# A change to a kernel

A Trainium2 kernel in raw Bass. Each change is traced through the code before it is run; then its result is given, and at the end why.

## The inputs

From the reference program:

~~~python
kernel_name = 'mk_gnn_resnorm_d4_gnn_r32_29bca6'
~~~

The reference program's inputs, by name, type and shape:

~~~text
x: float32 [3125, 128]
src: int32 [100000]
dst: int32 [100000]
edge_attr_32: float32 [100000, 32]
edge_attr_64: float32 [100000, 64]
edge_weight: float32 [100000]
L0_gnn_msg_w1: float32 [320, 128]
L0_gnn_msg_b1: float32 [128]
L0_gnn_ln1_g: float32 [128]
L0_gnn_ln1_b: float32 [128]
L0_gnn_msg_w2: float32 [128, 128]
L0_gnn_msg_b2: float32 [128]
L0_gnn_upd_w1: float32 [256, 128]
L0_gnn_upd_b1: float32 [128]
L0_gnn_ln2_g: float32 [128]
L0_gnn_ln2_b: float32 [128]
L0_gnn_upd_w2: float32 [128, 128]
L0_gnn_upd_b2: float32 [128]
L1_gnn_beta: float32 [1]
L1_gnn_eps: float32 [1]
L2_gnn_W1: float32 [160, 256]
L2_gnn_b1: float32 [256]
L2_gnn_g1: float32 [256]
L2_gnn_be1: float32 [256]
L2_gnn_W2: float32 [256, 128]
L2_gnn_b2: float32 [128]
L2_gnn_Wu: float32 [256, 128]
L2_gnn_bu: float32 [128]
L2_gnn_gu: float32 [128]
L2_gnn_beu: float32 [128]
L3_gnn_W: float32 [128, 256]
L3_gnn_b: float32 [128]
~~~

## The kernel

This version passes the check below. Parts that the changes do not touch are left out, as marked.

~~~python
import concourse.bass as bass
from concourse import mybir
from contextlib import ExitStack
from dataclasses import dataclass
from typing import Callable
P = 128
N = 3125
NBLK = 25
NPAD = NBLK * P
DUMMY = NPAD - 1
E = 100000
NCH = 784
EP = NCH * P
CB = 4
C2 = 2 * CB
C4 = 4 * CB
NBAT = NCH // CB
NG = NBAT // 2
GE = 2 * CB * P
TR = NPAD + P
# ... lines 21 to 23 left out
MID = 1600
# ... lines 25 to 28 left out
MAGIC = float(0x5f3759df)
EPS = 1e-5
# ... lines 31 to 36 stand in the diff
I32 = mybir.dt.int32
ALU = mybir.AluOpType
ACT = mybir.ActivationFunctionType
AX = mybir.AxisListType.X
class Signal:
    def __init__(self, sems, first, each):
        self.sems, self.first, self.each = sems, first, each
    def of(self, b):
        return self.sems[b % len(self.sems)]
    def at(self, b):
        n = len(self.sems)
        return self.first[b % n] + self.each * (b // n + 1)
class Signals:
    def __init__(self, nc, ctx):
        self.nc, self.ctx, self.sems, self.count = nc, ctx, {}, {}
    def one(self, name):
        return self.ctx.enter_context(self.nc.semaphore(name))
    def take(self, name, turns, n=1, each=1):
# ... lines 55 to 63 left out
class Count:
    def __init__(self, sem):
        self.sem, self.n = sem, 0
    def up(self):
        self.n += 1
        return 1
class Halves:
    def __init__(self, e, own):
        self.e, self.own, self.done = e, own, [None, None]
    def start(self, h, sem, n):
        self.done[h] = (sem, n)
    def one(self, h, fn, says=None):
        if self.done[h]:
            self.e.wait_ge(*self.done[h])
        ins = fn(slice(*HALF[h]))
        if says is None:
            ins.then_inc(self.own.sem, self.own.up())
            self.done[h] = (self.own.sem, self.own.n)
        else:
            ins.then_inc(says.of(h), 1)
            self.done[h] = (says.of(h), says.at(h))
# ... lines 85 to 93 left out
        self.t, self.words, self.at, self.top = t, words, 0, words
    def reset(self):
        self.at, self.top = 0, self.words
# ... lines 97 to 99 left out
    def get(self, *shape, dt=F32):
        n = 1
        for s in shape:
            n *= s
        w = n if dt not in (BF16, F16) else (n + 1) // 2
        w = (w + 7) // 8 * 8
        assert self.at + w <= self.top, (self.at, w)
        v = self.t[:, self.at:self.at + w]
        self.at += w
        if dt != F32:
            v = v.bitcast(dt)
        v = v[:, 0:n]
        if len(shape) == 2:
            v = v.rearrange("p (a b) -> p a b", b=shape[1])
        if len(shape) == 3:
            v = v.rearrange("p (a b c) -> p a b c", b=shape[1], c=shape[2])
        return v
def row(v, n):
    return v.rearrange("(a n) -> a n", a=1).to_broadcast([P, n])
def grow(v, g):
    return row(v[g * GE:(g + 1) * GE], GE)
def bc(v, n=NBLK):
    return v.unsqueeze(1).to_broadcast([P, n, v.shape[1]])
def bf(v, f=P):
    return v.unsqueeze(2).to_broadcast([P, v.shape[1], f])
# ... lines 125 to 127 left out
    return bass.IndirectOffsetOnAxis(ap=ap, axis=0)
# ... lines 129 to 140 left out
def build(nc, A, out):
    with ExitStack() as ctx:
        S = Signals(nc, ctx)
        one, take = S.one, S.take
        def sb(name, shape, dt=F32):
            return ctx.enter_context(nc.sbuf_tensor(name, [P] + shape, dt))
# ... lines 147 to 149 left out
        arena = Arena(sb("arena", [AW]), AW)
        PS = ctx.enter_context(nc.psum_tensor("PS", [P, 4096], F32))
        def bank(i, n=512):
# ... lines 153 to 155 left out
        iotaf = sb("iotaf", [P])
        pcol = sb("pcol", [1])
# ... lines 158 to 165 left out
        loF = sb("loF", [NCH])
        hiF = sb("hiF", [NCH])
        idxG = sb("idxG", [NCH], I32)
        wcol = sb("wcol", [NG])
# ... lines 170 to 181 left out
        small = sb("small", [16, NBLK])
        W1ab = sb("W1ab", [2 * P])
        We = sb("We", [2 * P])
        cols = sb("cols", [8])
# ... lines 186 to 197 left out
        dH = dram("dH", (EP,), F16)
# ... lines 199 to 206 left out
        T0 = dram("T0", (TR, 2 * P))
# ... lines 208 to 217 left out
        own = Count(one("s_own"))
        s_meet = one("s_meet")
        met = [0]
        def new_stage():
# ... lines 222 to 224 left out
            def meet(e, says=None, said=False):
                if not said:
                    (e.drain() if says is None else says()).then_inc(s_meet, 1)
# ... lines 228 to 231 left out
        def center(e, w, n, parts, c, says=None):
            e.tensor_reduce(small[0:parts, 6, c:c + 1], w, AX, ALU.add).then_inc(own.sem, own.up())
            e.wait_ge(own.sem, own.n)
            e.tensor_scalar(small[0:parts, 7, c:c + 1], small[0:parts, 6, c:c + 1], 1.0 / n, None,
                            ALU.mult).then_inc(own.sem, own.up())
            e.wait_ge(own.sem, own.n)
            ins = e.tensor_scalar(w, w, small[0:parts, 7, c:c + 1], None, ALU.subtract)
            if says is None:
                ins.then_inc(own.sem, own.up())
                e.wait_ge(own.sem, own.n)
            else:
                ins.then_inc(says, 1)
# ... lines 244 to 256 left out
        s_const, s_samp, s_table, s_dF = [one(n) for n in ("s_const", "s_samp", "s_table", "s_dF")]
        early = {}
        def edge_lists():
# ... lines 260 to 280 left out
            d0B, rel, out_w = arena.get(NG), arena.get(NG, 8), arena.get(NG, 8)
# ... lines 282 to 301 left out
            ld_w, ld_first, ld_d, ld_m, st = [take(n, t, 1, 16) for n, t in (
# ... lines 303 to 305 left out
            by_pe = {n: k + 1 for k, n in enumerate(("total", "owp"))}
# ... lines 307 to 364 left out
            def sort_dve(e):
                col = keyI.bitcast(F32)
                e.wait_ge(counted.of(0), counted.at(NBLK - KD - 1))
                e.tensor_scalar(keyI, dI, 17, 0x40000000, ALU.logical_shift_left, ALU.bitwise_or
                                ).then_inc(f_own.sem, f_own.up())
# ... lines 370 to 374 left out
                for w in range(NW):
                    e.wait_ge(f_k, 16 * (w + 1))
                    with e.Fori(0, NCH) as j:
                        e.tensor_scalar(jk, keys, col[:, bass.ds(j, 1)], 0.0, ALU.is_lt, ALU.add,
                                        accum_out=rk[:, bass.ds(j, 1)]).then_inc(f_loop, 1)
# ... lines 380 to 392 left out
                for q in range(NQ):
# ... lines 394 to 396 left out
                    e.tensor_copy(O[q % 2][0:FW, :], PS[0:FW, 0:J * P]).then_inc(f_o.of(0), 1)
# ... lines 398 to 403 left out
                e.tensor_copy(dstF[:, 448:784], PS[:, 1536:1872]).then_inc(f_first.of(0), 1)
                e.wait_ge(f_col.of(0), f_col.at(1))
                e.tensor_copy(sampB, PS[:, 3072:3856]).then_inc(f_own.sem, f_own.up())
                e.wait_ge(f_own.sem, f_own.n)
                dve_count(e, range(NBLK), junk[0], f_own)
                e.tensor_scalar(small[:, 0, KD:NBLK], small[:, 0, KD:NBLK], 2.0, -float(NCH), ALU.mult, ALU.add
                                ).then_inc(f_own.sem, f_own.up())
                e.wait_ge(f_own.sem, f_own.n)
            def sort_pe(e):
# ... lines 413 to 429 left out
                e.matmul(PS[:, 3584:3856], onesF[0:1, :], dstF[0:1, 512:784], start=True, stop=True).then_inc(f_col.of(0), 1)
# ... lines 431 to 442 left out
            def sp(e):
# ... lines 444 to 449 left out
                e.dma_start(dI, per_edge(A["dst"][1:EP + 1])).then_inc(ld_d.of(0), 16)
                e.dma_start(dP, per_edge(A["dst"][0:EP])).then_inc(ld_d.of(0), 16)
# ... lines 452 to 459 stand in the diff
                e.dma_start(cols[:, 0:1], A["L0_gnn_ln1_g"].rearrange("(n a) -> n a", a=1)).then_inc(ld_m.of(0), 16)
# ... lines 461 to 467 stand in the diff
                e.dma_start(stored[:, a:b, :], big[:, a:b, :]).then_inc(s_table, 16)
# ... lines 469 to 478 left out
                e.dma_start(per_edge(dH), dHt).then_inc(st.of(0), 16)
# ... lines 480 to 482 left out
                e.wait_ge(st.of(0), st.at(5))
# ... lines 484 to 490 stand in the diff
                    e.wait_ge(ld_x.of(h), ld_x.at(h))
# ... lines 492 to 497 left out
                    if g == 7:
                        e.wait_ge(s_dve, by_dve["part"])
                        e.matmul(PS[:, 3584:3585], onesF[:, :], kt[:, 0:1], start=True, stop=True).then_inc(s_pe, 1)
# ... lines 501 to 503 left out
                e.matmul(PS[:, 4000:4001], onesF[:, :], small[:, 13, 0:1], start=True, stop=True).then_inc(s_pe, 1)
            def dve_count(e, blocks, out, done):
                for b in blocks:
                    e.tensor_scalar(out, sampB, nodeid[:, b:b + 1], 0.0, ALU.is_le, ALU.add,
                                    accum_out=small[:, 0, b:b + 1]).then_inc(done.sem, done.up())
                    e.wait_ge(done.sem, done.n)
            def dve(e):
# ... lines 511 to 517 stand in the diff
                e.tensor_copy(sampB, sampI).then_inc(s_dve, 1)
                e.wait_ge(s_dve, by_dve["first"])
                dve_count(e, range(5), junk[1], own)
                e.wait_ge(ld_d.of(0), ld_d.at(1))
                e.tensor_copy(dFt, dI)
                e.tensor_copy(dPf, dP).then_inc(own.sem, own.up())
                e.wait_ge(own.sem, own.n)
                e.tensor_tensor(kb, dPf, dFt, ALU.is_gt).then_inc(own.sem, own.up())
                e.wait_ge(own.sem, own.n)
                e.tensor_reduce(kt[:, 0:1], kb, AX, ALU.add).then_inc(s_dve, 1)
                dve_count(e, range(5, KD), junk[1], own)
                e.wait_ge(ld_m.of(0), ld_m.at(10))
# ... lines 530 to 537 stand in the diff
                e.tensor_scalar(dHt, dFt, -float(MID), None, ALU.add)
                e.tensor_scalar(wI, wI, beta[:, 0:1], None, ALU.mult).then_inc(s_dve, 1)
                e.tensor_tensor(kt, dFt, dPf, ALU.is_equal).then_inc(own.sem, own.up())
# ... lines 541 to 544 left out
                e.tensor_copy(d0B, sampB.rearrange("p (g c) -> p g c", c=8)[:, :, 0]).then_inc(own.sem, own.up())
                e.wait_ge(own.sem, own.n)
# ... lines 547 to 553 stand in the diff
                e.scalar_tensor_tensor(out=rl, in0=dstF, scalar=-float(DUMMY), in1=fl, op0=ALU.add,
                                       op1=ALU.mult).then_inc(s_dve, 1)
# ... lines 556 to 564 stand in the diff
                e.wait_ge(own.sem, own.n)
                e.tensor_copy(loF[:, :], loI)
                e.tensor_copy(hiF[:, :], hiI)
                e.tensor_scalar(eF[:, :], eF[:, :], beta[:, 0:1], None, ALU.mult)
                e.wait_ge(s_pe, by_pe["owp"])
                e.tensor_copy(flag[:, 0:1], PS[:, 4000:4001])
                e.wait_ge(counted.of(0), counted.at(NBLK - KD - 1))
                e.tensor_scalar(small[:, 2, 0:KD], small[:, 0, 0:KD], -1.0, 0.0, ALU.add, ALU.max)
                e.tensor_scalar(small[:, 2, KD:NBLK], small[:, 0, KD:NBLK], 0.5, float(NCH // 2 - 1), ALU.mult, ALU.add
                                ).then_inc(own.sem, own.up())
                e.wait_ge(own.sem, own.n)
                e.tensor_scalar(small[:, 2, KD:NBLK], small[:, 2, KD:NBLK], 0.0, None, ALU.max
                                ).then_inc(own.sem, own.up())
# ... lines 578 to 584 left out
            def act(e):
                e.wait_ge(s_dve, by_dve["first"])
# ... lines 587 to 591 left out
                    e.activation(flat(big)[:, b0 * 2 * P:(b0 + n) * 2 * P], bank(g % 7, n * 2 * P), ACT.Copy
                                 ).then_inc(te.of(0), 1)
# ... lines 594 to 599 stand in the diff
                e.iota(iotaf[:, :], [[1, P]], base=0, channel_multiplier=0,
                       allow_small_or_imprecise_dtypes=True).then_inc(s_const, 1)
                e.iota(pcol[:, :], [[0, 1]], base=NPAD, channel_multiplier=1,
# ... lines 603 to 609 stand in the diff
                                pattern=[[-1, P]], channel_multiplier=1).then_inc(s_const, 1)
                e.memset(zrow[:, :], 0.0).then_inc(s_const, 1)
                e.memset(onep[:, :], 0.0).then_inc(s_const, 1)
                e.memset(arena.t[:, AW - NPAD:AW], 0.0).then_inc(s_const, 1)
# ... lines 614 to 619 left out
        def edge_rows(e, n0, n, t, c0, sem):
            src = A["ea64T"] if n == 64 else A["ea32T"]
            with e.If(unsorted["sp"] > 0):
                e.dma_start(t, eTs[n0:n0 + n, c0:c0 + GE]).then_inc(sem, 16)
            with e.Else():
                e.dma_start(t, src[:, c0:c0 + GE]).then_inc(sem, 16)
        class Spread:
            def __init__(self, M, n):
                self.M, self.n = M, n
                self.by_pe = [M * j + M - 1 for j in range(n)]
                self.pick_of = {b: j for j, b in enumerate(self.by_pe)}
                self.by_pool = [b for b in range(NBAT) if b not in self.pick_of]
# ... lines 632 to 643 stand in the diff
            def of_group(self, g):
                for b in (2 * g, 2 * g + 1):
# ... lines 646 to 654 stand in the diff
                e.wait_ge(O_.of(0), O_.at(b))
                if s >= 2:
# ... lines 657 to 674 left out
            def dve_count(self, e, g):
# ... lines 676 to 684 stand in the diff
                    before = 14 * s + 4 * (q - 1) + 2 + h if q else 14 * (s - 1) + 12 + h
                    e.wait_ge(self.step.of(0), self.step.at(before))
                w = min(self.W2, self.ng * self.W - q * self.W2)
                for c in range(CB):
                    k = CB * self.by_pe[2 * s + h] + c
# ... lines 690 to 697 stand in the diff
                e.wait_ge(self.oh.of(0), self.oh.at(8 * s + j // 2 * 2 + h))
                if u < 2:
                    e.wait_ge(self.c3.of(0), self.c3.at(2 * s + h))
                if h == 0 and 7 * s + j >= 1:
                    e.wait_ge(self.flushed.of(0), self.flushed.at(7 * s + j - 1))
                for c in range(CB):
                    for k in range(3):
                        ins = e.matmul(self.acc, self.parts[s % 2][h][:, k, c * P:(c + 1) * P],
# ... lines 706 to 714 stand in the diff
                    e.wait_ge(zeroed.of(0), zeroed.at(2 * KT - 1))
                e.wait_ge(self.step.of(0), self.step.at(14 * s + 2 * j + 1))
                a = flat(accT)[:, j * self.W:(j + 1) * self.W]
                e.tensor_tensor(a, a, self.acc, ALU.add).then_inc(self.flushed.of(0), 1)
        def L0_edges():
            meet = new_stage()
            NR = 8
# ... lines 722 to 728 stand in the diff
            sR = [arena.get(GE, dt=F16) for _ in range(2)]
# ... lines 730 to 737 stand in the diff
            Ob, R2 = [r[:, 0:CB, :] for r in OR], [r[:, CB:C2, :] for r in OR]
            Sm = [arena.get(CB, P) for _ in range(6)]
            Vm = [arena.get(CB, P) for _ in range(2)]
            ja = arena.get(C2, P, dt=BF16)
# ... lines 742 to 749 left out
            cs = [arena.get(C2) for _ in range(4)]
            psL = PS[:, 3984:3984 + C2]
            two = [arena.get(CB, dt=I32) for _ in range(2)]
            mg = [arena.get(C2) for _ in range(4)]
# ... lines 754 to 759 stand in the diff
            DX = arena.get(C2 + 1, NBLK)
            psC = PS[:, 0:1024]
            zz = bank(7, 50 * C2).rearrange("p (c t n) -> p c t n", t=2, n=NBLK)
            gs = take("gs", NBAT, NR, 16 * CB)
            gx = take("gx", NBAT, 1, 16 * C2)
            ld_e, ld_s, ld_w, ld_d = [take(n, NG, 2, 16) for n in ("le", "ls", "lw", "ld")]
            ld_k, ld_t = [take(n, NG, 2, c) for n, c in (("lk", 16), ("lt", 32))]
            so = take("so", NBAT, 2, 16)
            tab = take("tb", CB * len(pk.by_pool), KT, 16)
            ok, C, t_, S1, V, S2, S3, sq, ex, OTd, D, Da = [take(n, NBAT) for n in (
                "ok", "C", "t", "S1", "V", "S2", "S3", "sq", "ex", "OT", "D", "Da")]
# ... lines 771 to 773 left out
            A1, RHd, dm, DXd, mul, red = [take(n, k * NG) for n, k in (
# ... lines 775 to 781 stand in the diff
            sub = [xn[:, b, :] for b in range(NBLK)]
            def sp_rows(e, g):
                if g >= 2:
                    e.wait_ge(C.of(0), C.at(2 * g - 3))
                edge_rows(e, 0, 64, eT[g % 2][0:64, :], g * GE, ld_e.of(g))
                if g >= 2:
                    e.wait_ge(S1.of(0), S1.at(2 * g - 3))
# ... lines 789 to 798 stand in the diff
                e.dma_start(wR[g % 2], grow(wF, g)).then_inc(ld_w.of(g), 16)
            def sp_keep(e, g):
                if g >= 2:
                    e.wait_ge(scan.of(0), scan.at(2 * g - 3))
                e.dma_start(kR[g % 2], grow(keepR, g)).then_inc(ld_k.of(g), 16)
            def sp_node_counts(e):
                e.wait_ge(node.of(0), node.at(0))
                e.dma_start(ubR[0:1].rearrange("(a b) -> a b", a=1), onep[0:1, 0:1]).then_inc(s_ub, 16)
                with nc.allow_non_contiguous_dma(reason="3200 counts, once"):
                    e.dma_start(ubR[1:NPAD + 1].rearrange("(b p) -> p b", p=P), small[:, 4, :],
                                allow_slow_non_contiguous=True).then_inc(s_ub, 16)
            def sp_node_counts_back(e):
                e.wait_ge(s_ub, 32)
                with nc.allow_non_contiguous_dma(reason="3200 counts, once"):
                    e.dma_start(small[:, 5, :], ubR[0:NPAD].rearrange("(b p) -> p b", p=P),
                                allow_slow_non_contiguous=True).then_inc(s_ub, 16)
# ... lines 815 to 821 stand in the diff
                e.dma_start(H[b * CB * P:(b + 1) * CB * P, :].rearrange("(p c) f -> p c f", p=P), bc(zrow[:, 0:P], CB)
                            ).then_inc(st_none.of(0), 16)
            def sp_nodes_ahead(e):
# ... lines 825 to 832 left out
                for i, n in ((4, "L0_gnn_msg_b2"), (5, "L0_gnn_ln2_g"), (6, "L0_gnn_ln2_b")):
                    e.dma_start(cols[:, i:i + 1], A[n].rearrange("(n a) -> n a", a=1)).then_inc(st_none.of(0), 16)
# ... lines 835 to 885 left out
            def pe_C(e, b):
                g, h0 = b // 2, b % 2 * CB * P
                if b % 2 == 0:
                    e.wait_ge(ld_e.of(g), ld_e.at(g))
                    e.wait_ge(ld_t.of(g), ld_t.at(g))
                e.wait_ge(OTd.of(0), OTd.at(b))
# ... lines 892 to 901 stand in the diff
                for c in range(C2):
# ... lines 903 to 905 left out
            def pe_Z(e, g):
# ... lines 907 to 912 left out
                for c in range(C2):
                    ins = e.matmul(bank(7)[:, c * 50:(c + 1) * 50], OL[:, c, :],
                                   RH[:, c, :, :].rearrange("p a b -> p (a b)"), start=True, stop=True)
# ... lines 916 to 922 stand in the diff
                ins.then_inc(Z.of(0), 1)
# ... lines 924 to 929 left out
            def pe(e):
                meet(e)
                for i in range(NBAT + 10):
                    if 0 <= i - 6 < NBAT:
# ... lines 934 to 946 stand in the diff
                e.wait_ge(C.of(0), C.at(b))
                t = flat(Gs[b % NR])
                e.tensor_tensor(t, t, psC, ALU.add).then_inc(t_.of(0), 1)
            def dve_mul(e, b):
                g = b // 2
                ds, dsn = DS[g % 2], DS[(g + 1) % 2]
                e.wait_ge(DXd.of(0), DXd.at(g))
                e.tensor_tensor(ds[:, 0:C2, :], DX[:, 0:C2, :], zz[:, :, 1, :], ALU.mult)
                e.tensor_tensor(ds[:, C2, :], DX[:, C2, :], ds[:, C2, :], ALU.mult).then_inc(mul.of(0), 1)
                e.wait_ge(mul.of(0), mul.at(g))
                e.tensor_reduce(dsn[:, C2, :], ds.rearrange("p s n -> p n s"), AX, ALU.add).then_inc(red.of(0), 1)
            def dve_S1(e, b):
                g, h0 = b // 2, b % 2 * CB * P
# ... lines 960 to 973 left out
            def dve_dm(e, b):
                g = b // 2
                d, dn = DM[g % 2], DM[(g + 1) % 2]
                e.tensor_scalar(d[:, 0:C2, :], zz[:, :, 1, :], 0.5, -BIG, ALU.is_lt, ALU.mult).then_inc(dm.of(0), 1)
                e.wait_ge(dm.of(0), dm.at(4 * g))
                e.tensor_tensor(d[:, 0:C2, :], d[:, 0:C2, :], zz[:, :, 0, :], ALU.add).then_inc(dm.of(0), 1)
                e.wait_ge(dm.of(0), dm.at(4 * g + 1))
                e.tensor_reduce(dn[:, C2, :], d.rearrange("p s n -> p n s"), AX, ALU.max).then_inc(dm.of(0), 1)
                e.wait_ge(dm.of(0), dm.at(4 * g + 2))
                e.tensor_tensor(DX, d, bc(dn[:, C2, :], C2 + 1), ALU.subtract).then_inc(dm.of(0), 1)
# ... lines 984 to 993 left out
            def dve_S2(e, b):
                g, h0 = b // 2, b % 2 * CB * P
# ... lines 996 to 1002 left out
                for k in range(RS + 1):
                    if rooted and k >= 1:
                        dve_rs(e, b - 1, k)
                    if k % 3 == 0:
                        c = k // 3
                        ins = e.tensor_tensor_reduce(Vm[b % 2][:, c, :], Vm[b % 2][:, c, :],
                                                     wR[g % 2][:, h0 + c * P:h0 + (c + 1) * P], 1.0, -BIG,
# ... lines 1010 to 1013 left out
                if b in pk.turn_of:
                    e.scalar_tensor_tensor(out=mF[b % 2], in0=cn[b % 8], scalar=float(EP) / MASK,
                                           in1=srcF[:, CB * b:CB * b + CB], op0=ALU.mult, op1=ALU.add)
                e.tensor_scalar(mm[b % 4], mg[g % 4][:, o:o + CB], -1.0, None, ALU.mult).then_inc(S3.of(0), 1)
            def dve_D(e, b):
                g, o = b // 2, b % 2 * C2
                e.wait_ge(rs.of(0), rs.at(g * (RS + 1) + RS))
                t = Gs[b % NR].rearrange("p c (h f) -> p (c h) f", h=2)
                for k in range(C2 - ND):
                    ins = e.tensor_scalar(t[:, k, :], t[:, k, :], rst[g % 3][:, o + k:o + k + 1], None, ALU.mult)
                ins.then_inc(D.of(0), 1)
            def dve_A(e, b):
# ... lines 1026 to 1048 stand in the diff
                e.tensor_scalar(iA[b % 10], mF[b % 2], float((P - 1) * EP + MID), pcol[:, 0:1], ALU.add, ALU.min).then_inc(S4.of(0), 1)
            def dve_OT(e, b):
# ... lines 1051 to 1058 stand in the diff
                if b % 2 == 0:
# ... lines 1060 to 1062 left out
                e.tensor_tensor_scan(s1[b % 2], kR[g % 2][:, h0:h0 + CB * P], r1,
                                     s1[(b - 1) % 2][:, CB * P - 1:CB * P] if b else 0.0, ALU.mult, ALU.add
                                     ).then_inc(scan.of(0), 1)
            def dve_tools(e):
                for k in range(pk.W2 // P):
                    e.tensor_scalar(pk.iota[:, k * P:(k + 1) * P], iotaf[:, :], float(k * P), None, ALU.add)
# ... lines 1069 to 1075 left out
            def dve_ends(e):
                e.wait_ge(sub_at.of(0), sub_at.at(1))
                e.scalar_tensor_tensor(out=small[:, 4, :], in0=small[:, 2, :], scalar=float(P), in1=small[:, 3, :],
                                       op0=ALU.mult, op1=ALU.add).then_inc(own.sem, own.up())
                e.wait_ge(own.sem, own.n)
                at, hi, lo = [small[:, k, :].bitcast(I32) for k in (5, 6, 7)]
                e.tensor_scalar(at, small[:, 4, :], -1.0, 0.0, ALU.add, ALU.max).then_inc(own.sem, own.up())
# ... lines 1083 to 1086 left out
                e.tensor_scalar(at, at, 7, CB - 1, ALU.logical_shift_right, ALU.bitwise_and
                                ).then_inc(own.sem, own.up())
                e.wait_ge(own.sem, own.n)
                e.tensor_tensor(hi, hi, lo, ALU.bitwise_or).then_inc(own.sem, own.up())
# ... lines 1091 to 1093 left out
            def dve_degrees(e):
                e.wait_ge(s_ub, 48)
                e.tensor_tensor(deg[:, :], small[:, 4, :], small[:, 5, :], ALU.subtract)
                e.tensor_scalar(small[:, 6, :], endI[:, :], -float(EP), None, ALU.add).then_inc(own.sem, own.up())
                e.wait_ge(own.sem, own.n)
                e.tensor_scalar(has[:, :], deg[:, :], 0.5, None, ALU.is_gt).then_inc(own.sem, own.up())
                e.wait_ge(own.sem, own.n)
                e.tensor_tensor(small[:, 6, :], small[:, 6, :], has[:, :], ALU.mult).then_inc(own.sem, own.up())
                e.wait_ge(own.sem, own.n)
                e.tensor_scalar(endI[:, :], small[:, 6, :], float(EP), None, ALU.add)
            def dve(e):
                meet(e)
                e.memset(DM[0][:, C2, :], -BIG)
# ... lines 1107 to 1114 stand in the diff
                    if i == 10:
# ... lines 1116 to 1121 left out
                        dve_degrees(e)
                    if 0 <= i - 3 < NBAT:
# ... lines 1124 to 1130 stand in the diff
                        dve_later(e, (i - 6) // 2)
                    if 0 <= i - 7 < NBAT and (i - 7) % 2:
# ... lines 1133 to 1140 stand in the diff
                    if 0 <= i - 5 < NBAT:
                        dve_D(e, i - 5)
# ... lines 1143 to 1146 left out
                    if 0 <= i - 1 < NBAT:
# ... lines 1148 to 1154 stand in the diff
                e.tensor_copy(Sx[:, :], DS[NG % 2][:, C2, :])
            def act_X(e, b):
# ... lines 1157 to 1185 left out
            def act_O(e, b):
# ... lines 1187 to 1191 left out
                e.activation(flat(OR[b % 2]), PS[:, 2048:3072], ACT.Copy).then_inc(O_.of(0), 1)
# ... lines 1193 to 1247 left out
            def pool_outside(e, b, some):
                halves = T0.rearrange("r (h f) -> (r h) f", f=P)
                with e.If(some > 0):
                    for h in range(2):
                        e.tensor_scalar(two[h], idxG[:, CB * b:CB * b + CB], 2.0, float(1 - h), ALU.mult, ALU.add
                                        ).then_inc(s_two, 1)
                    e.wait_ge(gs.of(b), gs.at(b))
                    e.wait_ge(s_two, 2 * b + 2)
# ... lines 1256 to 1273 left out
            def pool(e):
# ... lines 1275 to 1287 left out
                for i in range(NAH, NBAT + 9):
                    if i == 9:
                        e.wait_ge(st_zero.of(0), st_zero.at(2 * KT - 1))
# ... lines 1291 to 1303 left out
        def gather_ends(e, ends, H, dst, first=0):
# ... lines 1305 to 1318 left out
            def of(self, h):
                return self.half[h].of(0)
            def at(self, h):
                a, b = HALF[h]
                return self.half[h].at(b - a - 1)
# ... lines 1324 to 1341 left out
            def of(self, h):
                return self.sig.of(self.u)
            def at(self, h):
                return self.sig.at(self.u)
# ... lines 1346 to 1367 left out
        def dve_counted(e, base, count):
# ... lines 1369 to 1371 left out
            ins.then_inc(own.sem, own.up())
            e.wait_ge(own.sem, own.n)
        def L0_nodes_L1_table():
            meet = new_stage()
            accT = arena.end(NBLK, P)
# ... lines 1377 to 1545 left out
        def scan_dve(e, b, nh, src, s, kR, ld_k, scan, B, op0, op1, init):
            g, h0, n = b // 2, (b % 2) * CB * P, len(s)
# ... lines 1548 to 1567 left out
        class Picks:
# ... lines 1569 to 1611 left out
            def dve_onehot(self, e, i):
                j, s = self.turn(i - self.lag)
                if j is None:
                    return
                if s == 0:
                    e.wait_ge(self.spread.of(0), self.spread.at(j))
                    if j >= 2:
                        e.wait_ge(self.picked.of(0), self.picked.at(j - 2))
                for n in self.blocks(s):
                    if n in self.on_dve:
                        e.tensor_scalar(self.OH[j % 2][:, n, :], self.sB[j % len(self.sB)], nodeid[:, n:n + 1], None,
                                        ALU.is_equal).then_inc(self.oh.of(0), 1)
# ... lines 1624 to 1641 left out
        def L1_edges():
# ... lines 1643 to 1645 left out
            NC = 4
# ... lines 1647 to 1653 left out
            by_pool, by_pe, turn_of = pk.by_pool, pk.by_pe, pk.turn_of
# ... lines 1655 to 1662 left out
            eq, er = [arena.get(256) for _ in range(NC)], [arena.get(256) for _ in range(NC)]
# ... lines 1664 to 1673 left out
            cutA, cutD, summed, first = take("sq", 2), take("t", 2), take("C", 2 * pk.n), take("r", pk.n)
# ... lines 1675 to 1952 left out
        def L2_edges():
# ... lines 1954 to 1961 left out
            eT = [arena.get(GE, dt=BF16) for _ in range(3)]
# ... lines 1963 to 1971 left out
            psC = PS[:, 0:1024]
# ... lines 1973 to 1976 left out
            C, t_, sq, D, T, r_, W, scan, B, O_ = [take(n, NBAT) for n in (
# ... lines 1978 to 2017 left out
            def pe_C(e, b):
                g, h0 = b // 2, (b % 2) * CB * P
# ... lines 2020 to 2254 left out
        def L3_edges():
# ... lines 2256 to 2262 left out
            by_pool, by_pe, turn_of = pk.by_pool, pk.by_pe, pk.turn_of
# ... lines 2264 to 2439 left out
def kernel(**inputs):
# ... lines 2441 to 2453 left out
    W = a.pop("L3_gnn_W")
# ... lines 2455 to 2460 left out
    feed, A = {}, {}
    for name, v in arrays.items():
        feed[f"in_{name}"] = np.ascontiguousarray(v)
        A[name] = nc.dram_tensor(f"in_{name}", v.shape, mybir.dt.from_np(v.dtype), kind="ExternalInput").ap()
# ... lines 2465 to 2468 left out
~~~

## The check

Each version is built for the chip and then run in the instruction-level simulator with its race detector on. The run must end, and the outputs must be finite and agree with the reference within bounds. A version can fail by a data race, a semaphore race, a deadlock, NaN or inf, wrong values, a read of memory that it has not written, or a refusal by the build. The simulator fills memory that was never written with NaN and refuses most reads of bytes that still belong to an earlier tile.

## Change 1, to the kernel above

~~~diff
--- before.py
+++ after.py
@@ -31,6 +31,7 @@
 RS = 11
 NOB = 8
 HALF = ((0, 16), (16, NBLK))
+WIN = 63
 F32 = mybir.dt.float32
 BF16 = mybir.dt.bfloat16
 F16 = mybir.dt.float16
@@ -452,8 +453,9 @@
                 e.dma_start(sI, per_edge(A["src"])).then_inc(ld_m.of(0), 16)
                 e.dma_start(wI, per_edge(A["edge_weight"])).then_inc(ld_m.of(0), 16)
                 e.dma_start(beta[:, :], row(A["L1_gnn_beta"], 1)).then_inc(ld_m.of(0), 16)
+                e.wait_ge(s_const, 1)
                 e.dma_start(We[0:64, 0:P], w1[2 * P:2 * P + 64, :]).then_inc(ld_m.of(0), 16)
-                e.dma_start(We[64:65, 0:P], A["L0_gnn_msg_b1"].rearrange("(a n) -> a n", a=1)).then_inc(ld_m.of(0), 16)
+                e.dma_start(We[127:128, 0:P], A["L0_gnn_msg_b1"].rearrange("(a n) -> a n", a=1)).then_inc(ld_m.of(0), 16)
                 e.dma_start(srcI[:, :], A["srcC"][:, :]).then_inc(ld_m.of(0), 16)
                 e.dma_start(dC, A["dstC"][:, :]).then_inc(ld_m.of(0), 16)
                 e.dma_start(eF[:, :], A["ewC"][:, :]).then_inc(ld_m.of(0), 16)
@@ -461,7 +463,7 @@
                 e.dma_start(cols[:, 1:2], A["L0_gnn_ln1_b"].rearrange("(n a) -> n a", a=1)).then_inc(ld_m.of(0), 16)
                 e.dma_start(epsc[:, :], row(A["L1_gnn_eps"], 1)).then_inc(ld_m.of(0), 16)
                 stored = T0[0:NPAD, :].rearrange("(b p) d -> p b d", p=P)
-                e.wait_ge(s_const, 10)
+                e.wait_ge(s_const, 11)
                 e.dma_start(T0[NPAD:TR, :].rearrange("p (a n) -> p a n", n=P), bc(zrow[:, 0:P], 2)).then_inc(s_table, 16)
                 a, b = HALF[0]
                 e.wait_ge(te.of(0), te.at(b // 2 - 1))
@@ -484,7 +486,7 @@
                 e.wait_ge(s_table, 48)
                 e.wait_ge(s_dF, 16)
             def pe(e):
-                e.wait_ge(s_const, 8)
+                e.wait_ge(s_const, 9)
                 e.wait_ge(s_dve, by_dve["w1"])
                 for g, (b, n) in enumerate(GT):
                     h = int(b >= HALF[0][1])
@@ -511,7 +513,7 @@
                 e.wait_ge(ld_w.of(0), ld_w.at(1))
                 center(e, W1ab[:, 0:P], P, P, 0)
                 center(e, W1ab[:, P:2 * P], P, P, 1, s_dve)
-                e.wait_ge(s_const, 8)
+                e.wait_ge(s_const, 9)
                 e.tensor_scalar(minus[:, :], nodeid[:, :], -1.0, None, ALU.mult)
                 e.tensor_scalar(half[:, :], nodeid[:, :], 0.5, None, ALU.add)
                 e.wait_ge(ld_first.of(0), ld_first.at(0))
@@ -530,8 +532,8 @@
                 e.tensor_copy(sFt, sI)
                 e.wait_ge(s_pe, by_pe["total"])
                 e.tensor_copy(flag[:, 1:2], PS[:, 3584:3585]).then_inc(s_dve, 1)
-                center(e, We[0:65, 0:P], P, 65, 2)
-                e.tensor_copy(We[0:65, P:2 * P], We[0:65, 0:P])
+                center(e, We[:, 0:P], P, P, 2)
+                e.tensor_copy(We[:, P:2 * P], We[:, 0:P])
                 with is_unsorted(e, "dve"):
                     sort_dve(e)
                 e.tensor_scalar(sHt, sFt, -float(MID), None, ALU.add)
@@ -547,7 +549,7 @@
                 e.tensor_tensor(rel, dstF.rearrange("p (g c) -> p g c", c=8), bf(d0B, 8), ALU.subtract
                                 ).then_inc(own.sem, own.up())
                 e.wait_ge(own.sem, own.n)
-                e.tensor_scalar(out_w, rel, float(P), None, ALU.is_ge).then_inc(own.sem, own.up())
+                e.tensor_scalar(out_w, rel, float(WIN), None, ALU.is_ge).then_inc(own.sem, own.up())
                 e.wait_ge(own.sem, own.n)
                 fl, rl = flat(out_w), flat(rel)
                 e.tensor_reduce(small[:, 13, 0:1], fl, AX, ALU.add)
@@ -556,9 +558,11 @@
                 e.wait_ge(s_dve, by_dve["ow"])
                 e.tensor_scalar(idxG[:, :], rl, float(DUMMY), None, ALU.add)
                 e.tensor_copy(d0I[:, :], d0B)
-                e.tensor_scalar(small[:, 12, 0:1], pcol[:, :], -float(NPAD), None, ALU.add).then_inc(own.sem, own.up())
-                e.wait_ge(own.sem, own.n)
-                e.tensor_scalar(wcol[:, :], d0B, small[:, 12, 0:1], -float(MID), ALU.add, ALU.add)
+                e.tensor_scalar(small[:, 12, 0:1], pcol[:, :], -float(NPAD + 64 + MID), None, ALU.add)
+                e.tensor_scalar(cols[:, 7:8], pcol[:, :], float(NPAD + 64 + WIN), None, ALU.is_lt
+                                ).then_inc(own.sem, own.up())
+                e.wait_ge(own.sem, own.n)
+                e.tensor_scalar(wcol[:, :], d0B, small[:, 12, 0:1], cols[:, 7:8], ALU.add, ALU.mult)
                 e.tensor_scalar(srcF[:, :], srcI[:, :], -float(MID), None, ALU.add)
                 e.tensor_scalar(loI, srcI[:, :], 127, None, ALU.bitwise_and)
                 e.tensor_scalar(hiI, srcI[:, :], 7, None, ALU.logical_shift_right).then_inc(own.sem, own.up())
@@ -594,6 +598,7 @@
                 for b in range(KD + len(early), NBLK):
                     act_count(e, b)
             def pool(e):
+                e.memset(We[:, :], 0.0).then_inc(s_const, 1)
                 e.memset(ident[:, :], 0.0).then_inc(s_const, 1)
                 e.memset(ltri[:, :], 1.0).then_inc(s_const, 1)
                 e.memset(onesF[:, :], 1.0).then_inc(s_const, 1)
@@ -603,7 +608,7 @@
                        allow_small_or_imprecise_dtypes=True).then_inc(s_const, 1)
                 e.iota(nodeid[:, :], [[P, NBLK]], base=0, channel_multiplier=1,
                        allow_small_or_imprecise_dtypes=True).then_inc(s_const, 1)
-                e.wait_ge(s_const, 6)
+                e.wait_ge(s_const, 7)
                 e.affine_select(out=ident[:, :], in_=ident[:, :], compare_op=ALU.not_equal, fill=1.0, base=0,
                                 pattern=[[-1, P]], channel_multiplier=1).then_inc(s_const, 1)
                 e.affine_select(out=ltri[:, :], in_=ltri[:, :], compare_op=ALU.is_ge, fill=0.0, base=0,
@@ -632,12 +637,12 @@
                 self.turn_of = {b: k for k, b in enumerate(self.by_pool)}
                 self.W, self.W2, self.ng = 448, 896, 7
                 self.first = 2 * M + 9
+                self.turns = [4 * M * k // 14 for k in range(14)]
                 n2 = n // 2
                 self.parts = [[arena.get(3, CB * P, dt=BF16) for _ in range(2)] for _ in range(2)]
                 self.OH = [arena.get(CB, self.W2, dt=BF16) for _ in range(2)]
                 self.iota = arena.get(self.W2, dt=F16)
                 self.rest = arena.get(CB * P)
-                self.hot = arena.get(CB, NBLK)
                 self.acc, self.psN = bank(6)[:, 0:self.W], PS[:, 4016:4016 + NBLK]
                 self.c1, self.r1, self.c2, self.c3 = [take(m, n) for m in ("c1", "r1", "c2", "c3")]
                 self.oh, self.step, self.flushed = take("oh", 8 * n2), take("sp", 14 * n2), take("fl", 7 * n2)
@@ -646,9 +651,11 @@
                     if b in self.pick_of:
                         return self.pick_of[b]
                 return None
-            def at(self, i):
-                s, u = divmod(i - self.first, 2 * self.M)
-                return (s, u) if 0 <= s < self.n // 2 and u < 14 else (None, None)
+            def at(self, t):
+                s, u = divmod(t - 2 * self.first, 4 * self.M)
+                if not 0 <= s < self.n // 2 or u not in self.turns:
+                    return None, None
+                return s, self.turns.index(u)
             def act_cut_1(self, e, b, R2, O_):
                 j = self.pick_of[b]
                 s = j // 2
@@ -676,9 +683,9 @@
                 j = self.of_group(g)
                 if j is not None:
                     e.tensor_tensor(outc[:, :], outc[:, :], self.psN, ALU.add)
-            def dve_onehot(self, e, i):
-                s, v = divmod(i + 1 - self.first, 2 * self.M)
-                if not 0 <= s < self.n // 2 or v >= 14 or v % 4 >= 2:
+            def dve_onehot(self, e, t):
+                s, v = self.at(t + 1)
+                if s is None or v % 4 >= 2:
                     return
                 q, h = v // 4, v % 4
                 if 4 * s + q >= 1:
@@ -690,8 +697,8 @@
                     ins = e.tensor_scalar(self.OH[h][:, c, 0:w], self.iota[:, 0:w], float(q * self.W2 - MID),
                                           srcF[:, k:k + 1], ALU.add, ALU.is_equal)
                 ins.then_inc(self.oh.of(0), 1)
-            def pe_step(self, e, i):
-                s, u = self.at(i)
+            def pe_step(self, e, t):
+                s, u = self.at(t)
                 if s is None:
                     return
                 j, h = u // 2, u % 2
@@ -706,9 +713,9 @@
                                        self.OH[h][:, c, j % 2 * self.W:(j % 2 + 1) * self.W],
                                        start=(h == 0 and c == 0 and k == 0), stop=(h == 1 and c == CB - 1 and k == 2))
                 ins.then_inc(self.step.of(0), 1)
-            def dve_flush(self, e, i, accT, zeroed):
-                s, v = divmod(i - 2 - self.first, 2 * self.M)
-                if not 0 <= s < self.n // 2 or v % 2 or v >= 14:
+            def dve_flush(self, e, t, accT, zeroed):
+                s, v = self.at(t - 1)
+                if s is None or v % 2 == 0:
                     return
                 j = v // 2
                 if s == 0 and j == 0:
@@ -722,7 +729,7 @@
             ND = 3
             NAH = 4
             accT = arena.end(NBLK, P)
-            pk = Spread(7, 26)
+            pk = Spread(5, 36)
             ahead = arena.end(NAH * CB, 2 * P)
             Gs = [ahead[:, CB * k:CB * k + CB, :] for k in range(NAH)] + [arena.get(CB, 2 * P) for _ in range(NR - NAH)]
             eT = [arena.get(GE) for _ in range(2)]
@@ -730,8 +737,7 @@
             wR = [arena.get(GE) for _ in range(2)]
             dR = [arena.get(GE, dt=F16) for _ in range(2)]
             kR = [arena.get(GE, dt=BF16) for _ in range(2)]
-            Tw = [arena.get(2 * P) for _ in range(2)]
-            OT = [arena.get(CB * P) for _ in range(2)]
+            Wt = [arena.get(2 * P) for _ in range(2)]
             r1, r2 = bank(2), [arena.get(CB, P) for _ in range(2)]
             s1 = [arena.get(CB * P) for _ in range(2)]
             OR = [arena.get(C2, P) for _ in range(2)]
@@ -754,6 +760,7 @@
             sg = [arena.get(C2) for _ in range(4)]
             OL = arena.get(C2, P)
             fst, first = arena.get(C2), arena.get(C2, 2)
+            eq = arena.get(C2, NBLK)
             RH = arena.get(C2, 2, NBLK)
             DM = [arena.get(C2 + 1, NBLK) for _ in range(2)]
             DS = [arena.get(C2 + 1, NBLK) for _ in range(2)]
@@ -775,7 +782,7 @@
                 ("A1", 2), ("RH", 1), ("dm", 4), ("DX", 1), ("mul", 1), ("red", 1))]
             rs = take("rs", NG * (RS + 1))
             s_ub = one("s_ub")
-            s_two = one("s_two")
+            s_two, s_wt = one("s_two"), one("s_wt")
             st_zero, st_none = take("stT", 2 * KT, 1, 16), take("n_x", 14 + 3 * ZB, 1, 16)
             node, sub_at, ld_sub = take("foldP", 1), take("foldA", 2), [take("ends0", 8, 1, 16), take("ends1", 17, 1, 16)]
             sampB = flat(xn[:, :, :])[:, 0:NCH]
@@ -789,10 +796,13 @@
                 e.dma_start(sR[g % 2], grow(sH, g)).then_inc(ld_s.of(g), 16)
                 if g >= 2:
                     e.wait_ge(OTd.of(0), OTd.at(2 * g - 3))
-                e.dma_start(dR[g % 2], grow(dH, g)).then_inc(ld_d.of(g), 16)
+                e.dma_start(dR[g % 2][64:P, :], dH[g * GE:(g + 1) * GE].rearrange("(a n) -> a n", a=1).to_broadcast([64, GE])
+                            ).then_inc(ld_d.of(g), 16)
+                if g < 2:
+                    e.wait_ge(s_wt, 1)
                 v = e.value_load(d0I[0:1, g:g + 1], min_val=0, max_val=NPAD - 1)
-                e.dma_start(Tw[g % 2][:, 0:P], T0[bass.ds(v, P), P:2 * P]).then_inc(ld_t.of(g), 16)
-                e.dma_start(Tw[g % 2][:, P:2 * P], T0[bass.ds(v, P), 0:P]).then_inc(ld_t.of(g), 16)
+                e.dma_start(Wt[g % 2][64:64 + WIN, 0:P], T0[bass.ds(v, WIN), P:2 * P]).then_inc(ld_t.of(g), 16)
+                e.dma_start(Wt[g % 2][64:64 + WIN, P:2 * P], T0[bass.ds(v, WIN), 0:P]).then_inc(ld_t.of(g), 16)
             def sp_weights(e, g):
                 if g >= 2:
                     e.wait_ge(S2.of(0), S2.at(2 * g - 3))
@@ -815,7 +825,7 @@
             def sp_table(e, k):
                 own_rows = tabs[k].rearrange("(p r) c -> p (r c)", p=P)
                 w = TR // P * XW
-                e.wait_ge(s_const, 11)
+                e.wait_ge(s_const, 12)
                 e.dma_start(own_rows[:, 0:NPAD], flat(accT)).then_inc(st_zero.of(0), 16)
                 e.dma_start(own_rows[:, NPAD:w], flat(accT)[:, 0:w - NPAD]).then_inc(st_zero.of(0), 16)
             def sp_zero_rows(e, H, b):
@@ -892,10 +902,8 @@
                 if b >= 1:
                     e.wait_ge(t_.of(0), t_.at(b - 1))
                 for c in range(CB):
-                    e.matmul(psC[:, c * 2 * P:(c + 1) * 2 * P], eT[g % 2][0:65, h0 + c * P:h0 + (c + 1) * P],
-                             We[0:65, :], start=True, stop=False)
-                    ins = e.matmul(psC[:, c * 2 * P:(c + 1) * 2 * P], OT[b % 2][:, c * P:(c + 1) * P], Tw[g % 2],
-                                   start=False, stop=True)
+                    ins = e.matmul(psC[:, c * 2 * P:(c + 1) * 2 * P], eT[g % 2][:, h0 + c * P:h0 + (c + 1) * P], Wt[g % 2],
+                                   start=True, stop=True)
                 ins.then_inc(C.of(0), 1)
             def pe_later(e, g):
                 e.wait_ge(S1.of(0), S1.at(2 * g + 1))
@@ -916,7 +924,7 @@
                 j = pk.of_group(g)
                 if j is not None:
                     for c in range(CB):
-                        ins = e.matmul(pk.psN, OL[:, pk.by_pe[j] % 2 * CB + c, :], pk.hot[:, c, :], start=(c == 0),
+                        ins = e.matmul(pk.psN, OL[:, pk.by_pe[j] % 2 * CB + c, :], eq[:, pk.by_pe[j] % 2 * CB + c, :], start=(c == 0),
                                        stop=(c == CB - 1))
                 if g + 1 < NG:
                     ins = pe_later(e, g + 1)
@@ -934,13 +942,14 @@
                         pe_T(e, i - 6)
                     if 0 <= i - 7 < NBAT:
                         pe_B(e, i - 7)
+                    pk.pe_step(e, 2 * i)
                     if 0 <= i - 2 < NBAT:
                         pe_C(e, i - 2)
                     if 0 <= i - 5 < NBAT + 2 and i % 2:
                         pe_Z(e, (i - 7) // 2)
                     if i - 7 in pk.turn_of:
                         pe_SS(e, i - 7)
-                    pk.pe_step(e, i)
+                    pk.pe_step(e, 2 * i + 1)
             def dve_t(e, b):
                 e.wait_ge(gs.of(b), gs.at(b))
                 e.wait_ge(ok.of(0), ok.at(b))
@@ -1026,23 +1035,15 @@
                 g = b // 2
                 e.wait_ge(later.of(0), later.at(g))
                 e.tensor_scalar(fst, cs[g % 4], 1.5, None, ALU.is_lt).then_inc(A1.of(0), 1)
-                for c in range(C2):
-                    k = C2 * g + c
-                    e.tensor_scalar(OL[:, c, :], iotaf[:, :], loF[:, k:k + 1], None, ALU.is_equal)
+                e.tensor_tensor(eq, bc(iotaf[:, 0:NBLK], C2), bf(hiF[:, C2 * g:C2 * g + C2], NBLK), ALU.is_equal)
+                e.tensor_tensor(OL, bc(iotaf[:, :], C2), bf(loF[:, C2 * g:C2 * g + C2], P), ALU.is_equal)
                 e.wait_ge(A1.of(0), A1.at(2 * g))
                 e.wait_ge(ex.of(0), ex.at(b))
                 e.tensor_tensor(first[:, :, 0], fst, mg[g % 4], ALU.mult)
                 e.tensor_tensor(first[:, :, 1], fst, sg[g % 4], ALU.mult).then_inc(A1.of(0), 1)
                 e.wait_ge(A1.of(0), A1.at(2 * g + 1))
-                for c in range(C2):
-                    k = C2 * g + c
-                    ins = e.scalar_tensor_tensor(out=RH[:, c, :, :], in0=bc(iotaf[:, 0:NBLK], 2), scalar=hiF[:, k:k + 1],
-                                                 in1=bf(first[:, c, :], NBLK), op0=ALU.is_equal, op1=ALU.mult)
-                j = pk.of_group(g)
-                if j is not None:
-                    for c in range(CB):
-                        k = CB * pk.by_pe[j] + c
-                        ins = e.tensor_scalar(pk.hot[:, c, :], iotaf[:, 0:NBLK], hiF[:, k:k + 1], None, ALU.is_equal)
+                ins = e.tensor_tensor(RH, eq.unsqueeze(2).to_broadcast([P, C2, 2, NBLK]),
+                                      first.unsqueeze(3).to_broadcast([P, C2, 2, NBLK]), ALU.mult)
                 ins.then_inc(RHd.of(0), 1)
             def dve_S4(e, b):
                 e.wait_ge(S3.of(0), S3.at(b))
@@ -1051,8 +1052,10 @@
                 g, h0 = b // 2, b % 2 * CB * P
                 if b % 2 == 0:
                     e.wait_ge(ld_d.of(g), ld_d.at(g))
-                e.tensor_scalar(OT[b % 2], dR[g % 2][:, h0:h0 + CB * P], wcol[:, g:g + 1], None, ALU.is_equal
-                                ).then_inc(OTd.of(0), 1)
+                if b >= 4:
+                    e.wait_ge(C.of(0), C.at(b - 4))
+                e.tensor_scalar(eT[g % 2][64:P, h0:h0 + CB * P], dR[g % 2][64:P, h0:h0 + CB * P], cols[64:P, 7:8],
+                                wcol[64:P, g:g + 1], ALU.mult, ALU.is_equal).then_inc(OTd.of(0), 1)
             def dve_scan(e, b):
                 g, h0 = b // 2, b % 2 * CB * P
                 e.wait_ge(r_.of(0), r_.at(b))
@@ -1107,8 +1110,9 @@
                 e.memset(DS[0][:, C2, :], 0.0)
                 for x2 in X2:
                     e.memset(x2[:, :, P:XW], 0.0)
-                for t in eT:
-                    e.memset(t[64:65, :], 1.0)
+                for t in Wt:
+                    ins = e.tensor_copy(t, We[:, :])
+                ins.then_inc(s_wt, 1)
                 for i in range(NBAT + 11):
                     if i == 8:
                         dve_tools(e)
@@ -1124,7 +1128,7 @@
                         dve_t(e, i - 3)
                     if 0 <= i - 8 < NBAT and i % 2:
                         dve_mul(e, i - 8)
-                    pk.dve_flush(e, i, accT, st_zero)
+                    pk.dve_flush(e, 2 * i, accT, st_zero)
                     if 0 <= i - 2 < NBAT:
                         dve_S1(e, i - 2)
                     if 0 <= i - 6 < NBAT + 2 and i % 2 == 0:
@@ -1133,8 +1137,10 @@
                         dve_dm(e, i - 7)
                         pk.dve_count(e, (i - 7) // 2)
                     pk.dve_cut_3(e, i - 9)
+                    pk.dve_onehot(e, 2 * i)
                     if 0 <= i - 3 < NBAT:
                         dve_S2(e, i - 3)
+                    pk.dve_flush(e, 2 * i + 1, accT, st_zero)
                     if i - 4 == NBAT - 1:
                         for j in range(RS + 1):
                             dve_rs(e, i - 4, j)
@@ -1148,7 +1154,7 @@
                         dve_OT(e, i - 1)
                     if 0 <= i - 6 < NBAT:
                         dve_scan(e, i - 6)
-                    pk.dve_onehot(e, i)
+                    pk.dve_onehot(e, 2 * i + 1)
                     pk.dve_cut_r(e, i - 8, R2)
                 e.wait_ge(red.of(0), red.at(NG - 1))
                 e.tensor_copy(Mx[:, :], DM[NG % 2][:, C2, :])
~~~

### Trace

1. The hunks, in order.
- `WIN = 63` is new.
- sp waits `s_const >= 1` before the `We` loads; the bias row moves from partition 64 to 127.
- The `s_const` waits 10, 8, 8, 6 and 11 become 11, 9, 9, 7 and 12; pool gains `memset(We)` as its first increment.
- `center` and the copy cover 128 partitions of `We`; `out_w` compares with 63.
- `small[:, 12]`, the new `cols[:, 7:8]` and `wcol` get new formulas.
- `Spread`: `turns`, half-trip time `t`, `hot` removed, `Spread(5, 36)`.
- `Tw` and `OT` give way to `Wt`; `eq` and `s_wt` are new.
- `dR` is loaded on partitions 64 to 127; table rows go to `Wt[64:127]`.
- `pe_C` issues one matmul per chunk; `pe_Z` reads `eq`.
- `dve_A` builds `eq`, `OL` and `RH` with broadcast `tensor_tensor`.
- `dve_OT` writes `eT[64:P]`; dve copies `We` into both `Wt`.
- `pe_step`, `dve_flush` and `dve_onehot` run twice per trip.

2. `s_const`. One increment is added in front, and each printed wait rises by one. Can `wait_ge(s_const, 1)` be met by another increment? Pool alone increments it in the printed lines, and the `We` memset comes first, so value 1 is that memset. Waits in omitted lines cannot be checked.

3. `We`. The memset zeroes all 256 columns, the DMAs fill rows 0 to 63 and 127, and dve waits `ld_m.at(10)`; the number of `ld_m` DMAs is unchanged. Rows 64 to 126 centre to zero. `center` ends with an `own` wait before the copy. A DMA into partition 127 alone is an ordinary dim-0 slice.

4. The one-hot. `pcol` is NPAD + p, so `small[:, 12]` is p − 64 − MID and `cols[:, 7]` is 1 for p < 127 and 0 at 127. `wcol` is (d0 + p − 64 − MID)·c. `dve_OT` compares (dst − MID)·c with it: row 64 + r is 1 where dst = d0 + r for r from 0 to 62, and row 127 compares two zeros under `is_equal` and gives the ones row for the bias. `Wt[64:127]` holds table rows d0 to d0 + 62, and `out_w` flags `rel >= 63`, which matches. Both pointer scalars are fp32 and start at partition 64 like the input. The `own` wait after the `cols[:, 7:8]` write orders it before `wcol`. The printed DMAs into `cols` touch columns 0, 1, 4, 5 and 6, which leaves column 7 to dve.

5. `Wt`. Dve copies `We` into both buffers and increments `s_wt` on the second copy; the Trainium skill, "PSUM — Partial Sum Buffer", states the VectorE queue is strict FIFO. Sp waits `s_wt` for g < 2 before it overwrites rows 64 to 126. PE waits `ld_t`, which follows from that. For g ≥ 2, `C.at(2g − 3)` at the top of `sp_rows` covers the last PE read of group g − 2 (batch 2g − 3). Could `s_wt` deadlock? Dve reaches the copies with only `meet` ahead of them.

6. `eT[64:P]`. The writer is `dve_OT(b)`, the last reader of those columns is `pe_C(b − 4)`, and `C.at(b − 4)` is the added wait. `pe_C` waits `OTd.at(b)`. The DMA writes only `eT[0:64]`. `dve_OT(b)` sits at trip b + 1 and `pe_C(b − 4)` at trip b − 2, so no cycle arises. With the `memset` of row 64 gone, every half of rows 64 to 127 is written by `dve_OT` before its first read.

7. The schedule. M = 5 gives `first` = 19 and `turns` = 20k // 14 = 0, 1, 2, 4, 5, 7, 8, 10, 11, 12, 14, 15, 17, 18. Step v of round s runs at t = 38 + 20s + turns[v].
- One-hots (v = 0, 1, 4, 5, 8, 9, 12, 13) are issued at turns[v] − 1, eight per round, and wait on step v − 2 or v − 2 + 14 of the round before, which has an earlier t.
- Flush j is issued at turns[2j + 1] + 1 and waits on step 2j + 1. Step 2j + 2 waits on it: for j = 0 the flush is at 2 and step 2 at 2; for j = 4 both are at 12 + … check: turns[9] = 12, flush at 13, step 10 at 14.
- For j = 0, `dve_flush(2i)` precedes nothing that needs step 2 unless `dve_t(i − 3)` does; that needs `pe_C` of trip i − 1, already issued.
- For j = 1 the flush and step 4 share odd t = 5. Dve reaches it after `dve_S2`; step 3 and the one-hot for v = 4 (t = 4) come earlier on both engines.
- The last round s = 17 ends at t = 38 + 340 + 18 = 396, trip 198, within `range(NBAT + 10)`; its flush at 397 is within dve's 207 trips.
- `by_pe` ends at 5·35 + 4 = 179 < 196.

8. `c3` and `parts`. Step u < 2 waits `c3.at(2s + h)`. For s = 0, batch 9 is cut by `dve_cut_3(i − 9)` at dve trip 18, and step 1 runs at t = 39, trip 19. The offset `2M + 9` starts the round one trip after that cut, as with M = 7. `parts[s % 2]` is rewritten for batch 10s + 24 while round s ends at trip 28 + 10s; the guard under `if s >= 2` is left out. `act_cut_1(b)` falls near trip b + 8, that is 10s + 32, later than 10s + 28, so a wait on the end of round s can be met.

9. `eq`. It is written at the head of `dve_A`, after `later.at(g)`. Is the read by `RH` in the same engine ordered? Two later instructions increment `A1` and are waited for (`A1.at(2g + 1)` is signalled by an instruction issued after the `eq` write), and the queue is FIFO, so it closes. PE reads `eq` in `pe_Z(g)`, covered with `OL` and `RH` by the increment of `RHd` on the last instruction; that wait is left out. Does `dve_A(g + 1)` overwrite `eq` too early? `pe_Z(g)` issues the `psN` matmuls and then `pe_later(e, g + 1)`. The Trainium skill, "TensorE: Matmul & The Clock Gate", states matmuls complete in program order, so `later.at(g + 1)` follows them. The `later` increment itself is left out. The column index `by_pe[j] % 2 * CB + c` equals k − C2·g for k = CB·b + c.

10. Operands and space. The broadcasts have at most three free dimensions, all fp32 in SBUF from partition 0. `Tw` and `Wt` are equal in size; `OT` (1024 words) and `hot` (104) go, `eq` (200) comes. The `take` counts grow with n, and `tab` shrinks with `by_pool` at 160 batches. `psN` and `acc` are unmoved.

11. Values with a narrower window. A sorted group has 1024 edges over about 32 nodes on average; edges at `rel >= 63` go to the `out_w` path, which the flag drives as before.

12. Weighing. No printed line leaves an access unordered, a wait unreachable or a value altered. The riskiest new access is the write to `eT[64:P]` by `dve_OT`, closed by `e.wait_ge(C.of(0), C.at(b - 4))`; the denser `Spread` schedule has waits in omitted lines and is the remaining risk, as a possible deadlock or race. The forecast is a pass.

Verdict before the run: it passes the check (chance of passing: 72 in 100).

### Result

The version passed the check. It also gave the right result on a Trainium2 chip.

## Why change 1 passed

A near version failed with a data race:

~~~text
PsumBankConflict: PSUM bank conflict (core 0): DVE READ(PS) and the earlier PE WRITE(PS) both use PSUM bank 6, partitions 0-31, and nothing orders them: the earlier instruction is PE instruction #539 and engine DVE is only synchronized with PE instructions through #511.
Prior Instruction I-10408 :  PE Matmult out=[dt.float32@PS_set+3072:[[4096, 128], [1, 448]]] in=[dt.bfloat16@arena_set+9280:[[82480, 128], [1, 448]], dt.bfloat16@arena_set+1408:[[82480, 128], [1, 128]]] start_tensor_calc=False stop_tensor_calc=False tile_size=(128, 128) tile_position=(0, 0)  update:S[sp0]++1
[cut]
~~~

From that version to this one:

~~~diff
--- before.py
+++ after.py
@@ -760,7 +760,5 @@
             sg = [arena.get(C2) for _ in range(4)]
             OL = arena.get(C2, P)
-            fst = arena.get(C2)
-            first = PS[:, 3992:3992 + 2 * C2].rearrange("p (c t) -> p c t", t=2)
-            iotaP, iotaS = PS[:, 3520:3584].bitcast(BF16), arena.get(P // 2)
+            fst, first = arena.get(C2), arena.get(C2, 2)
             eq = arena.get(C2, NBLK)
             RH = arena.get(C2, 2, NBLK)
@@ -785,5 +783,5 @@
             rs = take("rs", NG * (RS + 1))
             s_ub = one("s_ub")
-            s_two, s_wt, s_iota = one("s_two"), one("s_wt"), one("s_iota")
+            s_two, s_wt = one("s_two"), one("s_wt")
             st_zero, st_none = take("stT", 2 * KT, 1, 16), take("n_x", 14 + 3 * ZB, 1, 16)
             node, sub_at, ld_sub = take("foldP", 1), take("foldA", 2), [take("ends0", 8, 1, 16), take("ends1", 17, 1, 16)]
@@ -1038,8 +1036,6 @@
                 e.wait_ge(later.of(0), later.at(g))
                 e.tensor_scalar(fst, cs[g % 4], 1.5, None, ALU.is_lt).then_inc(A1.of(0), 1)
-                if g == 0:
-                    e.wait_ge(s_iota, 1)
-                e.tensor_tensor(eq, bc(iotaP[:, 0:NBLK], C2), bf(hiF[:, C2 * g:C2 * g + C2], NBLK), ALU.is_equal)
-                e.tensor_tensor(OL, bc(iotaP, C2), bf(loF[:, C2 * g:C2 * g + C2], P), ALU.is_equal)
+                e.tensor_tensor(eq, bc(iotaf[:, 0:NBLK], C2), bf(hiF[:, C2 * g:C2 * g + C2], NBLK), ALU.is_equal)
+                e.tensor_tensor(OL, bc(iotaf[:, :], C2), bf(loF[:, C2 * g:C2 * g + C2], P), ALU.is_equal)
                 e.wait_ge(A1.of(0), A1.at(2 * g))
                 e.wait_ge(ex.of(0), ex.at(b))
@@ -1118,7 +1114,4 @@
                     ins = e.tensor_copy(t, We[:, :])
                 ins.then_inc(s_wt, 1)
-                e.tensor_copy(iotaS.bitcast(BF16), iotaf[:, :]).then_inc(own.sem, own.up())
-                e.wait_ge(own.sem, own.n)
-                e.tensor_copy(PS[:, 3520:3584], iotaS).then_inc(s_iota, 1)
                 for i in range(NBAT + 11):
                     if i == 8:
~~~

The comparisons that build `eq` and `OL` in `dve_A` read `iotaf` from SBUF, so they make no VectorE access to the bank that holds `self.acc`, `bank(6)[:, 0:self.W]`. In `L0_edges` the printed VectorE read of that bank is in `dve_flush`. It follows `e.wait_ge(self.step.of(0), self.step.at(14 * s + 2 * j + 1))`, and the next group in `pe_step` waits on `self.flushed`.

The near version put `iotaP` at `PS[:, 3520:3584]`. Bank 6 spans columns 3072 to 3583 and `acc` ends at 3519, so the bytes are disjoint but the bank is shared. The message names a 448-column matmul at `PS_set+3072` with `update:S[sp0]`, which is a `pe_step` matmul into `acc`. The DVE reader is cut from the message. It must be the `eq` or the `OL` line reading `iotaP`: those are the only reads of bank 6 that the diff takes away, since `first` at columns 3992 to 4007 lay in bank 7, and `dve_flush` waits on the steps. By the message, DVE had waited for PE instructions through #511 only, short of #539.

The Trainium skill, "PSUM — Partial Sum Buffer", gives the rule: two engines on one bank and quadrant collide even at different addresses, and colliding readers mostly get wrong data. The message likewise goes by bank 6 and partitions 0-31. The near version on a chip: not run.

The trace in hindsight. The forecast was right. Step 10 held the deciding fact, the broadcasts "all fp32 in SBUF", but no step tested PSUM banks for `dve_A`. Step 12 named the `eT[64:P]` write as riskiest; the near version points at bank 6 instead. Step 9 miscounts: the `fst` line, which increments `A1` first, is issued before the `eq` write, so only one later instruction increments `A1`; the wait on `A1.at(2 * g + 1)` still closes the read. Step 7 reverses an order: the code calls `dve_t(e, i - 3)` before `dve_flush(e, 2 * i, ...)`, not after it; its conclusion stands, since `pe_C(i - 3)` and step 1 are both issued in the trip before. Its "both are at 12" for j = 4 was wrong and is corrected in the same line. Step 8 rested on the left-out guard under `if s >= 2` and on a guessed trip for `act_cut_1`. Step 9 rested on the left-out `RHd` wait and `later` increment, step 11 on unseen flag handling. The pass with the race detector on settles the feared deadlock or race in the denser `Spread` schedule for the simulator; the chip run gave the right result.

To carry over. When a change places a constant or scratch operand in spare PSUM columns, work out its bank (column // 512) and check that every VectorE or ScalarE access to it is ordered by a semaphore against each matmul that writes that bank and quadrant, since disjoint columns do not separate them.
